# Full pre-norm block (paged causal latent attention and top-2 MoE) as one raw Bass kernel with hand-placed semaphores

A Trainium2 kernel in raw Bass, reviewed for correctness before it was run.

## The reference

~~~python
import numpy as np
import jax
import jax.numpy as jnp
def _softmax(x, axis=-1):
    return jax.nn.softmax(x, axis=axis)
def _gelu(x):
    return jax.nn.gelu(x, approximate=True)
def _silu(x):
    return jax.nn.silu(x)
def _sigmoid(x):
    return jax.nn.sigmoid(x)
def _layernorm(x, axis=-1, eps=1e-05):
    m = jnp.mean(x, axis=axis, keepdims=True)
    v = jnp.var(x, axis=axis, keepdims=True)
    return (x - m) / jnp.sqrt(v + eps)
def _scatter_add(tgt, idx, src, axis=0):
    return tgt.at[idx].add(src)
def _segment_sum(src, seg, n):
    return jax.ops.segment_sum(src, seg, n)
kernel_name = 'mk_seq_preln_d1_jaxref_r8_678c91'
def setup_inputs(seed: int=0):
    np.random.seed(seed)
    _w = jnp.asarray
    def _L0_attn_setup():
        import jax, jax.numpy as jnp
        import numpy as np
        N_HEAD = 16
        PAGE_SIZE = 32
        ROPE_THETA = 10000.0
        def _rope_tables(T, D, dtype):
            inv = 1.0 / ROPE_THETA ** (np.arange(0, D, 2, dtype=np.float32) / D)
            ang = np.outer(np.arange(T, dtype=np.float32), inv)
            return (jnp.asarray(np.cos(ang), dtype), jnp.asarray(np.sin(ang), dtype))
        def _apply_rope(x, cos, sin):
            x1 = x[..., 0::2]
            x2 = x[..., 1::2]
            c = cos[None, :, None, :]
            s = sin[None, :, None, :]
            out = jnp.stack([x1 * c - x2 * s, x1 * s + x2 * c], axis=-1)
            return out.reshape(x.shape)
        key = jax.random.key(seed)
        ks = jax.random.split(key, 6)
        B, T, E = (2, 256, 128)
        L = E // 2
        sc = lambda fan: 1.0 / np.sqrt(fan)
        return {'x': jax.random.normal(ks[0], (B, T, E), jnp.float32), 'wq': jax.random.normal(ks[1], (E, E), jnp.float32) * sc(E), 'w_down': jax.random.normal(ks[2], (E, L), jnp.float32) * sc(E), 'wk_up': jax.random.normal(ks[3], (L, E), jnp.float32) * sc(L), 'wv_up': jax.random.normal(ks[4], (L, E), jnp.float32) * sc(L), 'wo': jax.random.normal(ks[5], (E, E), jnp.float32) * sc(E)}
    _L0_attn_in = _L0_attn_setup()
    def _L0_ffn_setup():
        import jax, jax.numpy as jnp
        import numpy as np
        TOP_K = 2
        NUM_EXPERTS = 8
        DIM = 128
        HIDDEN = 352
        BS, SLEN = (2, 128)
        def _grouped_ffn(x, w1, w2, w3, counts):
            num_experts = w1.shape[0]
            ends = jnp.cumsum(counts)
            starts = ends - counts
            t = jnp.arange(x.shape[0])
            out = jnp.zeros((x.shape[0], w2.shape[-1]), x.dtype)
            for e in range(num_experts):
                m = ((t >= starts[e]) & (t < ends[e])).astype(x.dtype)[:, None]
                xe = x * m
                h = jax.nn.silu(xe @ w1[e]) * (xe @ w3[e])
                out = out + h @ w2[e] * m
            return out
        key = jax.random.key(seed)
        k = jax.random.split(key, 5)
        std = 0.02
        return {'x': jax.random.normal(k[0], (BS, SLEN, DIM), jnp.float32), 'gate_w': jax.random.normal(k[1], (NUM_EXPERTS, DIM), jnp.float32) * std, 'expert_bias': jnp.zeros((NUM_EXPERTS,), jnp.float32), 'w1': jax.random.normal(k[2], (NUM_EXPERTS, DIM, HIDDEN), jnp.float32) * std, 'w2': jax.random.normal(k[3], (NUM_EXPERTS, HIDDEN, DIM), jnp.float32) * std, 'w3': jax.random.normal(k[4], (NUM_EXPERTS, DIM, HIDDEN), jnp.float32) * std}
    _L0_ffn_in = _L0_ffn_setup()
    _d = {'L0_attn_x': _L0_attn_in['x'], 'L0_attn_wq': _L0_attn_in['wq'], 'L0_attn_w_down': _L0_attn_in['w_down'], 'L0_attn_wk_up': _L0_attn_in['wk_up'], 'L0_attn_wv_up': _L0_attn_in['wv_up'], 'L0_attn_wo': _L0_attn_in['wo'], 'L0_ffn_gate_w': _L0_ffn_in['gate_w'], 'L0_ffn_expert_bias': _L0_ffn_in['expert_bias'], 'L0_ffn_w1': _L0_ffn_in['w1'], 'L0_ffn_w2': _L0_ffn_in['w2'], 'L0_ffn_w3': _L0_ffn_in['w3']}
    _x0 = _d['L0_attn_x']
    _d['L0_attn_x'] = jax.random.normal(jax.random.fold_in(jax.random.key(seed), 1), (4, 512, 128), dtype=_x0.dtype)
    del _x0
    return _d
def reference(L0_attn_x, L0_attn_wq, L0_attn_w_down, L0_attn_wk_up, L0_attn_wv_up, L0_attn_wo, L0_ffn_gate_w, L0_ffn_expert_bias, L0_ffn_w1, L0_ffn_w2, L0_ffn_w3):
    def _L0_attn_ref(x, wq, w_down, wk_up, wv_up, wo):
        import jax, jax.numpy as jnp
        import numpy as np
        N_HEAD = 16
        PAGE_SIZE = 32
        ROPE_THETA = 10000.0
        def _rope_tables(T, D, dtype):
            inv = 1.0 / ROPE_THETA ** (np.arange(0, D, 2, dtype=np.float32) / D)
            ang = np.outer(np.arange(T, dtype=np.float32), inv)
            return (jnp.asarray(np.cos(ang), dtype), jnp.asarray(np.sin(ang), dtype))
        def _apply_rope(x, cos, sin):
            x1 = x[..., 0::2]
            x2 = x[..., 1::2]
            c = cos[None, :, None, :]
            s = sin[None, :, None, :]
            out = jnp.stack([x1 * c - x2 * s, x1 * s + x2 * c], axis=-1)
            return out.reshape(x.shape)
        B, T, E = x.shape
        H = N_HEAD
        D = E // H
        q = (x @ wq).reshape(B, T, H, D)
        lat = x @ w_down
        k = (lat @ wk_up).reshape(B, T, H, D)
        v = (lat @ wv_up).reshape(B, T, H, D)
        cos, sin = _rope_tables(T, D, x.dtype)
        q = _apply_rope(q, cos, sin)
        k = _apply_rope(k, cos, sin)
        scale = 1.0 / jnp.sqrt(jnp.asarray(D, x.dtype))
        scores = jnp.einsum('bqhd,bkhd->bhqk', q, k) * scale
        pages = jnp.arange(T) // PAGE_SIZE
        allowed = pages[None, :] <= pages[:, None]
        scores = jnp.where(allowed[None, None], scores, jnp.finfo(scores.dtype).min)
        attn = jax.nn.softmax(scores, axis=-1)
        out = jnp.einsum('bhqk,bkhd->bqhd', attn, v).reshape(B, T, E)
        return out @ wo
    def _L0_ffn_ref(x, gate_w, expert_bias, w1, w2, w3):
        import jax, jax.numpy as jnp
        import numpy as np
        TOP_K = 2
        NUM_EXPERTS = 8
        DIM = 128
        HIDDEN = 352
        BS, SLEN = (2, 128)
        def _grouped_ffn(x, w1, w2, w3, counts):
            num_experts = w1.shape[0]
            ends = jnp.cumsum(counts)
            starts = ends - counts
            t = jnp.arange(x.shape[0])
            out = jnp.zeros((x.shape[0], w2.shape[-1]), x.dtype)
            for e in range(num_experts):
                m = ((t >= starts[e]) & (t < ends[e])).astype(x.dtype)[:, None]
                xe = x * m
                h = jax.nn.silu(xe @ w1[e]) * (xe @ w3[e])
                out = out + h @ w2[e] * m
            return out
        bs, slen, dim = x.shape
        num_experts = gate_w.shape[0]
        xf = x.reshape(bs * slen, dim)
        scores = jax.nn.softmax((xf @ gate_w.T).astype(jnp.float32), axis=-1)
        _, sel = jax.lax.top_k(scores + expert_bias, TOP_K)
        top_scores = jnp.take_along_axis(scores, sel, axis=1).reshape(-1)
        sel_flat = sel.reshape(-1)
        counts = jnp.zeros((num_experts,), jnp.int32).at[sel_flat].add(1)
        order = jnp.argsort(sel_flat, stable=True)
        top_scores_sorted = top_scores[order]
        token_idx = order // TOP_K
        routed = xf[token_idx] * top_scores_sorted[:, None].astype(xf.dtype)
        routed_out = _grouped_ffn(routed, w1, w2, w3, counts)
        out = jnp.zeros_like(xf).at[token_idx].add(routed_out)
        return out.reshape(bs, slen, dim)
    x = L0_attn_x
    x = x + _L0_attn_ref(_layernorm(x, axis=-1), L0_attn_wq, L0_attn_w_down, L0_attn_wk_up, L0_attn_wv_up, L0_attn_wo)
    x = x + _L0_ffn_ref(_layernorm(x, axis=-1), L0_ffn_gate_w, L0_ffn_expert_bias, L0_ffn_w1, L0_ffn_w2, L0_ffn_w3)
    return x
_drawn_inputs = setup_inputs
def setup_inputs(seed=0):
    import zlib
    import numpy as np
    out = dict(_drawn_inputs(seed))
    spreads = {'L0_ffn_expert_bias': (0.0, 0.8)}
    factors = {'L0_ffn_gate_w': 8.0, 'L0_ffn_w1': 8.0, 'L0_ffn_w2': 8.0, 'L0_ffn_w3': 8.0}
    for name, (base, spread) in spreads.items():
        noise = np.random.default_rng([zlib.crc32(name.encode()), seed]).standard_normal(out[name].shape)
        drawn = base * np.exp(spread * noise) if base else spread * noise
        out[name] = jnp.asarray(drawn.astype(out[name].dtype))
    for name, factor in factors.items():
        out[name] = (out[name] * factor).astype(out[name].dtype)
    return out
~~~

## The kernel

A first version; none has passed the check yet.

The kernel computes the whole layer on one core: layer norm, rotary attention with a page mask, output projection and residual, then a second norm, top-2 routing and eight experts. Rotated queries and keys are split into three bf16 parts and stacked on partitions with mask and shift rows, so one bf16 matmul gives fp32-grade, masked, max-shifted scores. Row maxima of one sequence are interleaved with scores and values of the previous one. The MoE runs every expert on every token tile with zero weight for unselected experts, and its buffers reuse the dead stack area.

~~~python
from contextlib import ExitStack
import numpy as np
import concourse.bass as bass
from concourse import mybir
F32 = mybir.dt.float32
BF16 = mybir.dt.bfloat16
U32 = mybir.dt.uint32
ALU = mybir.AluOpType
ACT = mybir.ActivationFunctionType
AXX = mybir.AxisListType.X
P = 128
NB, T, E = 4, 512, 128
H = 16
D = E // H
L = E // 2
PAGE = 32
NPAGE = T // PAGE
QT = T // P
NT = NB * QT
EPS = 1e-5
SCALE = 1.0 / float(np.sqrt(D))
PARTS = 3
MASK_ROW = PARTS * PARTS * D
SHIFT_ROW = MASK_ROW + NPAGE
ROWS = SHIFT_ROW + PARTS
BIG = 2.0 ** 126
SR = PARTS * H * QT // 2
HG = 4
NHG = H // HG
AUG = 32
NE, HID = 8, 352
HJ = [(0, 128), (128, 128), (256, 96)]
MAX_UNITS = ([(3, h, 1) for h in range(H)] + [(2, h, 1) for h in range(H)]
             + [(1, h, 2) for h in range(0, H, 2)] + [(0, h, 4) for h in range(0, H, 4)])
NMU = len(MAX_UNITS)
NG = NHG * QT
NPAIR = 2 * NG
def constants():
    bf = mybir.dt.np(BF16)
    inv = 1.0 / 10000.0 ** (np.arange(0, D, 2, dtype=np.float32) / D)
    ang = np.outer(np.arange(T, dtype=np.float32), inv)
    cos, sin = np.cos(ang).astype(np.float32).T, np.sin(ang).astype(np.float32).T
    rope = np.empty((D, H, 2, T), np.float32)
    for d in range(D):
        rope[d, :, 0] = cos[d // 2]
        rope[d, :, 1] = sin[d // 2] if d % 2 else -sin[d // 2]
    page = np.arange(T) // PAGE
    rows = np.arange(NPAGE)[:, None]
    k_rows = np.concatenate([(page[None] == rows), np.ones((PARTS, T))]).astype(np.float32)
    q_rows = np.where(page[None] < rows, -BIG, 0.0).astype(np.float32)
    return {
        "c_rope": rope.reshape(P, 2 * T),
        "c_krows": k_rows.astype(bf),
        "c_qrows": q_rows.astype(bf),
        "c_eye": np.eye(P, dtype=np.float32),
        "c_eye16": np.eye(P).astype(bf),
        "c_expert": np.tile(np.arange(NE, dtype=np.float32), (P, 1)),
    }
def build_block(nc, x, wq, w_down, wk_up, wv_up, wo, gate_w, expert_bias, w1, w2, w3, out,
                c_rope, c_krows, c_qrows, c_eye, c_eye16, c_expert):
    ds = bass.ds
    with ExitStack() as ctx:
        def sb(name, shape, dt=F32):
            return ctx.enter_context(nc.sbuf_tensor(name, shape, dt))
        def ps(name, shape, dt=F32):
            return ctx.enter_context(nc.psum_tensor(name, shape, dt))
        def sem(name):
            return ctx.enter_context(nc.semaphore(name))
        parts_dram = nc.dram_tensor("parts_dram", (NB, 2, PARTS, P, T), BF16, kind="Internal").ap()
        shift_dram = nc.dram_tensor("shift_dram", (NB, PARTS * H * QT, P), BF16, kind="Internal").ap()
        heads_dram = nc.dram_tensor("heads_dram", (NB, NHG * P, T), F32, kind="Internal").ap()
        stack = sb("stack", [P, 2, NB, H * T], BF16)
        q_stack, k_stack = stack[:, 0], stack[:, 1]
        x_sb = sb("x_sb", [P, NT, E])
        numer = sb("numer", [P, NT * E])
        v_all = sb("v_all", [P, NT, E])
        v_aug = sb("v_aug", [P, QT, H, AUG])
        work = sb("work", [P, 8 * T])
        rope = sb("rope", [P, 2, T])
        parts = sb("parts", [P, 2, PARTS, T], BF16)
        xT = sb("xT", [P, T])
        heads_sb = sb("heads_sb", [P, 2, T])
        w_raw = sb("w_raw", [P, 4, E])
        wd_sb = sb("wd_sb", [P, L])
        wdT = sb("wdT", [L, E])
        w_proj = sb("w_proj", [P, 5, E])
        eye = sb("eye", [P, P])
        eye16 = sb("eye16", [P, P], BF16)
        stats = sb("stats", [P, NT, 6])
        moments = sb("moments", [P, NT, 2])
        rstd = sb("rstd", [P, NT])
        negmax = sb("negmax", [P, H * QT])
        shift_rest = sb("shift_rest", [P, H * QT])
        shift = sb("shift", [P, PARTS, H * QT], BF16)
        shiftT = sb("shiftT", [SR, 2, P], BF16)
        gw_sb = sb("gw_sb", [NE, E])
        gwT = sb("gwT", [P, NE])
        bias_sb = sb("bias_sb", [P, NE])
        expert_no = sb("expert_no", [P, NE])
        rot = work[:, 0:4 * T].rearrange("p (w k t) -> p w k t", w=2, k=2)
        rotated = work[:, 4 * T:6 * T].rearrange("p (w t) -> p w t", w=2)
        rest = work[:, 6 * T:8 * T].rearrange("p (w t) -> p w t", w=2)
        prob = work[:, :].rearrange("p (s g t) -> p s g t", s=2, g=HG)
        area = stack[:, :, :, :].rearrange("p w b n -> p (w b n)").bitcast(F32)
        SEQ = H * T // 2
        denom = area[:, 0:NB * T]
        w13 = area[:, NB * T:NB * T + NE * 2 * HID].rearrange("p (e w n) -> p e w n", e=NE, w=2)
        assert NB * T + NE * 2 * HID <= 2 * SEQ
        k_area = area[:, NB * SEQ:]
        w2_sb = k_area[:, 0:NE * 3 * E].rearrange("p (e j n) -> p e j n", e=NE, j=3)
        assert NE * 3 * E <= SEQ
        xn = numer[:, 0:QT * E].rearrange("p (t e) -> p t e", e=E)
        xn2 = v_all
        xn2T = k_area[:, SEQ:SEQ + NT * P]
        route = k_area[:, SEQ + NT * P:SEQ + NT * P + 12 * NT * NE].rearrange("p (k t e) -> p k t e", k=12, t=NT)
        assert NT * P + 12 * NT * NE <= SEQ
        weight = route[:, 11].rearrange("p t e -> p (t e)")
        gate = work[:, 0:2 * HID].rearrange("p (s n) -> p s n", s=2)
        hid = work[:, 2 * HID:4 * HID].rearrange("p (s n) -> p s n", s=2)
        hidT = work[:, 4 * HID:4 * HID + 6 * P].rearrange("p (s n) -> p s n", s=2)
        stage = work[:, 4 * HID + 6 * P:4 * HID + 8 * P].rearrange("p (s n) -> p s n", s=2)
        y_sb = work[:, 4 * HID + 8 * P:4 * HID + 10 * P].rearrange("p (s n) -> p s n", s=2)
        assert 4 * HID + 10 * P <= 8 * T
        ps_a = ps("ps_a", [P, 2, T])
        ps_b = ps("ps_b", [P, 4, T])
        ps_o = ps("ps_o", [P, T])
        ps_m = ps("ps_m", [P, T])
        ps_b2 = ps_b[:, :, :].rearrange("p (s w) t -> p s w t", s=2)
        shiftT_ps = ps_m[0:SR, 0:P].bitcast(BF16).rearrange("p (k q) -> p k q", k=2)
        shift_cols = shift[:, :, :].rearrange("p k c -> p (k c)")
        x_loaded = [sem(f"x_loaded{b}") for b in range(NB)]
        w_loaded = sem("w_loaded")
        c_loaded = sem("c_loaded")
        rows_loaded = sem("rows_loaded")
        stats_done, moments_done, var_done = sem("stats_done"), sem("moments_done"), sem("var_done")
        std_done, rstd_done, xn_ready = sem("std_done"), sem("rstd_done"), sem("xn_ready")
        wdT_ps, wdT_done, wkv_ps, w_ready = sem("wdT_ps"), sem("wdT_done"), sem("wkv_ps"), sem("w_ready")
        xT_ps, xT_copied = sem("xT_ps"), sem("xT_copied")
        proj_done, rope_read = sem("proj_done"), sem("rope_read")
        v_ps, v_copied = sem("v_ps"), sem("v_copied")
        rope_added = [sem("q_rotated"), sem("k_rotated")]
        split_step = sem("split_step")
        parts_ready = [sem("q_parts_ready"), sem("k_parts_ready")]
        parts_saved = [sem("q_parts_saved"), sem("k_parts_saved")]
        stack_loaded = sem("stack_loaded")
        max_scores, max_read = sem("max_scores"), sem("max_read")
        shift_step, shift_ready = sem("shift_step"), sem("shift_ready")
        shiftT_done, shiftT_copied = sem("shiftT_done"), sem("shiftT_copied")
        shift_saved, shift_loaded = sem("shift_saved"), sem("shift_loaded")
        aug_filled, v_aug_ready = sem("aug_filled"), sem("v_aug_ready")
        scores_ready, exp_done, pv_done = sem("scores_ready"), sem("exp_done"), sem("pv_done")
        heads_copied = sem("heads_copied")
        heads_saved = [sem("heads_saved0"), sem("heads_saved1")]
        sums_loaded = [sem(f"sums_loaded{b}") for b in range(NB)]
        w13_loaded, w2_loaded, g_loaded = sem("w13_loaded"), sem("w2_loaded"), sem("g_loaded")
        inv_done, normed, wo_done, x2_ready = sem("inv_done"), sem("normed"), sem("wo_done"), sem("x2_ready")
        stats2_done, moments2_done, var2_done = sem("stats2_done"), sem("moments2_done"), sem("var2_done")
        std2_done, rstd2_done, xn2_ready = sem("std2_done"), sem("rstd2_done"), sem("xn2_ready")
        gwT_ps, gwT_done = sem("gwT_ps"), sem("gwT_done")
        xn2T_ps, xn2T_copied, logits_done = sem("xn2T_ps"), sem("xn2T_copied"), sem("logits_done")
        route_step, gate_exp = sem("route_step"), sem("gate_exp")
        staged = [sem("staged0"), sem("staged1")]
        up_done, gate_done, hid_done = sem("up_done"), sem("gate_done"), sem("hid_done")
        hidT_ps, hidT_copied, hidT_copied2, down_done = sem("hidT_ps"), sem("hidT_copied"), sem("hidT_copied2"), sem("down_done")
        y_ready = sem("y_ready")
        y_saved = [sem("y_saved0"), sem("y_saved1")]
        block = ctx.enter_context(nc.Block())
        x_tiles = x.rearrange("b (t p) e -> p (b t) e", p=P)
        out_tiles = out.rearrange("b (t p) e -> p (b t) e", p=P)
        @block.sync
        def _(sp):
            for b in range(NB):
                sp.dma_start(x_sb[:, QT * b:QT * (b + 1), :], x_tiles[:, QT * b:QT * (b + 1), :]).then_inc(x_loaded[b], 16)
            for b in range(NB):
                sp.dma_start(q_stack[MASK_ROW:SHIFT_ROW, b, :].rearrange("p (h t) -> p h t", h=H),
                             c_qrows.unsqueeze(1).to_broadcast([NPAGE, H, T])).then_inc(rows_loaded, 16)
                sp.dma_start(k_stack[MASK_ROW:ROWS, b, :].rearrange("p (h t) -> p h t", h=H),
                             c_krows.unsqueeze(1).to_broadcast([NPAGE + PARTS, H, T])).then_inc(rows_loaded, 16)
            with sp.Fori(0, NB) as b:
                for w in range(2):
                    sp.wait_ge(parts_ready[w], b + 1)
                    sp.dma_start(parts_dram[b, w].rearrange("k p t -> p k t"), parts[:, w]).then_inc(parts_saved[w], 16)
                sp.wait_ge(stack_loaded, b * STACK_DMAS)
                for w in range(2):
                    sp.wait_ge(parts_saved[w], b * 16 + 16)
                    rows = parts_dram[b, w].rearrange("k (d h) t -> k d (h t)", d=D)
                    for k in range(PARTS):
                        r0 = PARTS * D * k
                        if w == 0:
                            for j in range(PARTS):
                                sp.dma_start(q_stack[r0 + D * j:r0 + D * (j + 1), b, :], rows[k]).then_inc(stack_loaded, 16)
                        else:
                            sp.dma_start(k_stack[r0:r0 + PARTS * D, b, :],
                                         rows.rearrange("k d n -> (k d) n")).then_inc(stack_loaded, 16)
            def load_shift(b):
                sp.wait_ge(shiftT_copied, b + 1)
                sp.dma_start(shift_dram[b].rearrange("(k c) q -> c k q", k=2), shiftT[:]).then_inc(shift_saved, 16)
                sp.wait_ge(shift_saved, b * 16 + 16)
                sp.dma_start(q_stack[SHIFT_ROW:ROWS, b, :], shift_dram[b].rearrange("(k c) q -> k (c q)", k=PARTS)).then_inc(shift_loaded, 16)
            def save_heads(b):
                for hg in range(NHG):
                    sp.wait_ge(heads_copied, b * NHG + hg + 1)
                    sp.dma_start(heads_dram[b, hg * P:(hg + 1) * P, :], heads_sb[:, hg % 2, :]).then_inc(heads_saved[hg % 2], 16)
            load_shift(0)
            with sp.Fori(1, NB) as b:
                save_heads(b - 1)
                load_shift(b)
            save_heads(NB - 1)
            for b in range(NB):
                for s in range(2):
                    sp.wait_ge(heads_saved[s], 16 * 2 * (b + 1))
                rows = heads_dram[b].rearrange("(h r) t -> h r t", r=AUG)
                if b == 0:
                    sp.wait_ge(pv_done, NG)
                for h in range(H):
                    sp.dma_start(numer[h * D:(h + 1) * D, b * T:(b + 1) * T], rows[h, 0:D, :]).then_inc(sums_loaded[b], 16)
                    sp.dma_start(denom[h * D:(h + 1) * D, b * T:(b + 1) * T], rows[h, D:2 * D, :]).then_inc(sums_loaded[b], 16)
            with sp.Fori(0, NT // 2) as tp:
                for s in range(2):
                    sp.wait_ge(y_ready, tp * 2 + s + 1)
                    sp.dma_start(out_tiles[:, ds(tp * 2 + s, 1), :], y_sb[:, s:s + 1, :]).then_inc(y_saved[s], 16)
            for s in range(2):
                sp.wait_ge(y_saved[s], 16 * NT // 2)
        @block.gpsimd
        def _(pool):
            nc.gpsimd.memset(v_aug[:, :, :, D:2 * D], 1.0).then_inc(aug_filled, 1)
            nc.gpsimd.memset(v_aug[:, :, :, 2 * D:AUG], 0.0).then_inc(aug_filled, 1)
            with pool.Fori(0, NB) as b:
                for w in range(2):
                    step = b * 8 + 4 * w
                    pool.wait_ge(rope_read, b * 4 + 2 * (w + 1))
                    pool.wait_ge(split_step, step)
                    nc.gpsimd.tensor_tensor(rotated[:, w], rot[:, w, 0], rot[:, w, 1], ALU.add).then_inc(split_step, 1)
                    pool.wait_ge(parts_saved[w], b * 16)
                    nc.gpsimd.tensor_tensor(parts[:, w, 0], rot[:, w, 0], rot[:, w, 1], ALU.add).then_inc(rope_added[w], 1)
                    pool.wait_ge(rope_added[w], b + 1)
                    pool.wait_ge(split_step, step + 1)
                    nc.gpsimd.tensor_tensor(rest[:, w], rotated[:, w], parts[:, w, 0], ALU.subtract).then_inc(split_step, 1)
                    nc.gpsimd.tensor_tensor(parts[:, w, 1], rotated[:, w], parts[:, w, 0], ALU.subtract).then_inc(split_step, 1)
                    pool.wait_ge(split_step, step + 3)
                    nc.gpsimd.tensor_tensor(parts[:, w, 2], rest[:, w], parts[:, w, 1], ALU.subtract).then_inc(split_step, 1)
                    pool.wait_ge(split_step, step + 4)
                    pool.sem_inc(parts_ready[w], 1)
            with pool.Fori(0, NB) as b:
                pool.wait_ge(v_copied, b + 1)
                pool.wait_ge(pv_done, b * NG)
                pool.wait_ge(aug_filled, 2)
                nc.gpsimd.tensor_copy(v_aug[:, :, :, 0:D],
                                      v_all[:, ds(b * QT, QT), :].rearrange("p t (h d) -> p t h d", h=H)).then_inc(v_aug_ready, 1)
            pool.wait_ge(rstd2_done, 1)
            pool.wait_ge(moments2_done, NT)
            for t in range(NT):
                nc.gpsimd.tensor_scalar(xn2[:, t], x_sb[:, t], moments[:, t, 0:1], rstd[:, t:t + 1],
                                        ALU.subtract, ALU.mult).then_inc(xn2_ready, 1)
            pool.wait_ge(xn2T_copied, NB)
            with pool.Fori(0, NT // 2) as tp:
                for s in range(2):
                    pool.wait_ge(up_done, tp * 16)
                    nc.gpsimd.tensor_copy(stage[:, s, :], xn2T[:, ds(tp * 2 * P + s * P, P)]).then_inc(staged[s], 1)
        @block.scalar
        def _(act):
            loads = [(w_raw[:, 0], wq), (wd_sb[:], w_down), (w_raw[0:L, 1], wk_up), (w_raw[0:L, 2], wv_up),
                     (w_raw[:, 3], wo)]
            for dst, src in loads:
                act.dma_start(dst, src).then_inc(w_loaded, 16)
            for dst, src in ((eye[:], c_eye), (eye16[:], c_eye16), (rope[:].rearrange("p k t -> p (k t)"), c_rope),
                             (expert_no[:], c_expert)):
                act.dma_start(dst, src).then_inc(c_loaded, 16)
            act.dma_start(gw_sb[:], gate_w).then_inc(g_loaded, 16)
            act.dma_start(bias_sb[:], expert_bias.unsqueeze(0).to_broadcast([P, NE])).then_inc(g_loaded, 16)
            act.wait_ge(var_done, 1)
            nc.scalar.activation(rstd[:], rstd[:], ACT.Sqrt).then_inc(std_done, 1)
            with act.Fori(0, NB) as b:
                act.wait_ge(xT_ps, b + 1)
                act.wait_ge(v_ps, b)
                nc.scalar.copy(xT[:], ps_o[:]).then_inc(xT_copied, 1)
                act.wait_ge(v_ps, b + 1)
                nc.scalar.copy(v_all[:, ds(b * QT, QT), :].rearrange("p t e -> p (t e)"), ps_a[:, 0]).then_inc(v_copied, 1)
            act.wait_ge(split_step, 8 * NB)
            def copy_heads(b, hg):
                act.wait_ge(pv_done, b * NG + QT * (hg + 1))
                act.wait_ge(heads_saved[hg % 2], b * 32 + 16 * (hg // 2))
                nc.scalar.copy(heads_sb[:, hg % 2, :], ps_o[:]).then_inc(heads_copied, 1)
            with act.Fori(0, NB) as b:
                for hg in range(NHG):
                    for kt in range(QT):
                        g = hg * QT + kt
                        n = T - P * kt
                        act.wait_ge(pv_done, b * NG + max(g - 1, 0))
                        for j in range(2):
                            act.wait_ge(scores_ready, b * NPAIR + 2 * g + j + 1)
                            nc.scalar.activation(prob[:, g % 2, 2 * j:2 * j + 2, 0:n], ps_b2[:, j, :, 0:n], ACT.Exp,
                                                 scale=SCALE).then_inc(exp_done, 1)
                        if kt == 0 and hg > 0:
                            copy_heads(b, hg - 1)
                copy_heads(b, NHG - 1)
            act.wait_ge(pv_done, 2 * NG)
            act.wait_ge(max_read, NB * NMU)
            for e in range(NE):
                act.dma_start(w13[:, e, 0, :], w1[e]).then_inc(w13_loaded, 16)
                act.dma_start(w13[:, e, 1, :], w3[e]).then_inc(w13_loaded, 16)
                for j, (j0, nj) in enumerate(HJ):
                    act.dma_start(w2_sb[0:nj, e, j, :], w2[e, j0:j0 + nj, :]).then_inc(w2_loaded, 16)
            act.wait_ge(var2_done, 1)
            nc.scalar.activation(rstd[:], rstd[:], ACT.Sqrt).then_inc(std2_done, 1)
            for b in range(NB):
                act.wait_ge(xn2T_ps, b + 1)
                nc.scalar.copy(xn2T[:, b * T:(b + 1) * T], ps_b[:, b]).then_inc(xn2T_copied, 1)
            act.wait_ge(route_step, 2)
            nc.scalar.activation(route[:, 2], route[:, 1], ACT.Exp).then_inc(gate_exp, 1)
            act.wait_ge(route_step, ROUTE_STEPS)
            with act.Fori(0, NT // 2) as tp:
                def silu(n):
                    act.wait_ge(up_done, tp * 16 + n + 1)
                    act.wait_ge(hid_done, tp * 16 + max(n - 1, 0))
                    nc.scalar.activation(gate[:, n % 2, :], ps_a[:, n % 2, 0:HID], ACT.Silu,
                                         scale=weight[:, ds(tp * 16 + n, 1)]).then_inc(gate_done, 1)
                def copyT(n):
                    act.wait_ge(hidT_ps, tp * 16 + n + 1)
                    act.wait_ge(down_done, tp * 16 + max(n - 1, 0))
                    nc.scalar.copy(hidT[:, n % 2, 0:2 * P], ps_b[:, 2 + n % 2, 0:2 * P]).then_inc(hidT_copied, 1)
                for n in range(16):
                    silu(n)
                    if n:
                        copyT(n - 1)
                copyT(15)
        @block.vector
        def _(dve):
            def norm_stats(src, stats_done, moments_done, var_done, std_done, rstd_done):
                for t in range(NT):
                    nc.vector.bn_stats(stats[:, t, :], src[:, t, :]).then_inc(stats_done, 1)
                for t in range(NT):
                    dve.wait_ge(stats_done, t + 1)
                    nc.vector.bn_aggr(moments[:, t, :], stats[:, t, :]).then_inc(moments_done, 1)
                dve.wait_ge(moments_done, NT)
                nc.vector.tensor_scalar(rstd[:], moments[:, :, 1], EPS, None, ALU.add).then_inc(var_done, 1)
                dve.wait_ge(std_done, 1)
                nc.vector.reciprocal(rstd[:], rstd[:]).then_inc(rstd_done, 1)
            for b in range(NB):
                dve.wait_ge(x_loaded[b], 16)
            norm_stats(x_sb, stats_done, moments_done, var_done, std_done, rstd_done)
            def permuted(i, src):
                v = src.rearrange("p (h i two) -> p i two h", i=D // 2, two=2)
                own = w_proj[:, i].rearrange("p (i two h) -> p i two h", i=D // 2, two=2)
                swapped = w_proj[:, i + 1].rearrange("p (i two h) -> p i two h", i=D // 2, two=2)
                for c in range(2):
                    nc.vector.tensor_copy(own[:, :, c], v[:, :, c]).then_inc(w_ready, 1)
                    nc.vector.tensor_copy(swapped[:, :, c], v[:, :, 1 - c]).then_inc(w_ready, 1)
            dve.wait_ge(w_loaded, 16 * 5)
            permuted(0, w_raw[:, 0])
            dve.wait_ge(wdT_ps, 1)
            nc.vector.tensor_copy(wdT[:], ps_m[0:L, 0:E]).then_inc(wdT_done, 1)
            dve.wait_ge(wkv_ps, 1)
            permuted(2, ps_m[:, 0:E])
            nc.vector.tensor_copy(w_proj[:, 4], ps_m[:, E:2 * E]).then_inc(w_ready, 1)
            dve.wait_ge(c_loaded, 16 * 4)
            def rotate(b, w):
                dve.wait_ge(rope_added[w], b)
                for c in range(2):
                    dve.wait_ge(proj_done, b * 4 + 2 * w + c + 1)
                    nc.vector.tensor_tensor(rot[:, w, c], ps_b[:, 2 * w + c], rope[:, c], ALU.mult).then_inc(rope_read, 1)
            def normalise(b):
                dve.wait_ge(xT_ps, b)
                for j in range(QT):
                    t = b * QT + j
                    nc.vector.tensor_scalar(xn[:, j], x_sb[:, ds(t, 1), :].rearrange("p a e -> p (a e)"),
                                            moments[:, ds(t, 1), 0], rstd[:, ds(t, 1)],
                                            ALU.subtract, ALU.mult).then_inc(xn_ready, 1)
            dve.wait_ge(rstd_done, 1)
            normalise(0)
            with dve.Fori(0, NB - 1) as b:
                rotate(b, 0)
                normalise(b + 1)
                rotate(b, 1)
            rotate(NB - 1, 0)
            rotate(NB - 1, 1)
            with dve.Fori(0, NB) as b:
                dve.wait_ge(shift_step, b * 4)
                m3 = negmax[:, :].rearrange("p (h q) -> p q h", q=QT)
                for n, (qt, h, nh) in enumerate(MAX_UNITS):
                    keys = P * (qt + 1)
                    dve.wait_ge(max_scores, b * NMU + n + 1)
                    nc.vector.tensor_reduce(m3[:, qt, h:h + nh],
                                            ps_a[:, n % 2, 0:nh * keys].rearrange("p (a k) -> p a k", a=nh),
                                            AXX, ALU.max, negate=True).then_inc(max_read, 1)
                dve.wait_ge(max_read, b * NMU + NMU)
                dve.wait_ge(shiftT_done, b)
                nc.vector.tensor_copy(shift[:, 0], negmax[:]).then_inc(shift_step, 1)
                dve.wait_ge(shift_step, b * 4 + 1)
                nc.vector.tensor_tensor(shift_rest[:], negmax[:], shift[:, 0], ALU.subtract).then_inc(shift_step, 1)
                dve.wait_ge(shift_step, b * 4 + 2)
                nc.vector.tensor_copy(shift[:, 1], shift_rest[:]).then_inc(shift_step, 1)
                dve.wait_ge(shift_step, b * 4 + 3)
                nc.vector.tensor_tensor(shift[:, 2], shift_rest[:], shift[:, 1], ALU.subtract).then_inc(shift_step, 1)
                dve.wait_ge(shiftT_done, b + 1)
                dve.wait_ge(shift_saved, b * 16)
                nc.vector.tensor_copy(shiftT[:], shiftT_ps).then_inc(shiftT_copied, 1)
            for b in range(NB):
                cols = slice(b * T, (b + 1) * T)
                dve.wait_ge(sums_loaded[b], 16 * 2 * H)
                nc.vector.reciprocal(denom[:, cols], denom[:, cols]).then_inc(inv_done, 1)
                dve.wait_ge(inv_done, b + 1)
                nc.vector.tensor_tensor(numer[:, cols], numer[:, cols], denom[:, cols], ALU.mult).then_inc(normed, 1)
            for b in range(NB):
                xb = x_sb[:, QT * b:QT * (b + 1), :].rearrange("p t e -> p (t e)")
                dve.wait_ge(wo_done, b + 1)
                nc.vector.tensor_tensor(xb, ps_b[:, b], xb, ALU.add).then_inc(x2_ready, 1)
            dve.wait_ge(x2_ready, NB)
            norm_stats(x_sb, stats2_done, moments2_done, var2_done, std2_done, rstd2_done)
            dve.wait_ge(gwT_ps, 1)
            nc.vector.tensor_copy(gwT[:], ps_m[:, 0:NE]).then_inc(gwT_done, 1)
            step = [0]
            def routed(instruction):
                step[0] += 1
                instruction.then_inc(route_step, 1)
                dve.wait_ge(route_step, step[0])
            logits = ps_a[:, 0, 0:NT * NE].rearrange("p (t e) -> p t e", e=NE)
            probs, biased, top, chosen = route[:, 3], route[:, 4], route[:, 5], route[:, 6]
            number = route[:, 7]
            col = route[:, 0, :, 0:1]
            over = lambda a: a.to_broadcast([P, NT, NE])
            dve.wait_ge(logits_done, 1)
            routed(nc.vector.tensor_reduce(route[:, 0, :, 0], logits, AXX, ALU.max))
            routed(nc.vector.tensor_tensor(route[:, 1], logits, over(col), ALU.subtract))
            dve.wait_ge(gate_exp, 1)
            routed(nc.vector.tensor_reduce(route[:, 0, :, 1], route[:, 2], AXX, ALU.add))
            routed(nc.vector.reciprocal(route[:, 0, :, 2], route[:, 0, :, 1]))
            routed(nc.vector.tensor_tensor(probs, route[:, 2], over(route[:, 0, :, 2:3]), ALU.mult))
            routed(nc.vector.tensor_tensor(biased, probs, bias_sb[:].unsqueeze(1).to_broadcast([P, NT, NE]), ALU.add))
            for t in range(NT):
                routed(nc.vector.max(top[:, t], biased[:, t]))
            for t in range(NT):
                routed(nc.vector.max_index(chosen[:, t].bitcast(U32), top[:, t], biased[:, t]))
            routed(nc.vector.tensor_copy(number, chosen.bitcast(U32)))
            for k in range(2):
                routed(nc.vector.tensor_tensor(route[:, 8 + k], expert_no[:].unsqueeze(1).to_broadcast([P, NT, NE]),
                                               over(number[:, :, k:k + 1]), ALU.is_equal))
            routed(nc.vector.tensor_tensor(route[:, 10], route[:, 8], route[:, 9], ALU.add))
            routed(nc.vector.tensor_tensor(route[:, 11], route[:, 10], probs, ALU.mult))
            assert step[0] == ROUTE_STEPS, step[0]
            with dve.Fori(0, NT // 2) as tp:
                def product(n):
                    dve.wait_ge(gate_done, tp * 16 + n + 1)
                    dve.wait_ge(hidT_ps, tp * 16 + max(n - 1, 0))
                    nc.vector.scalar_tensor_tensor(hid[:, n % 2, :], ps_b[:, n % 2, 0:HID],
                                                   weight[:, ds(tp * 16 + n, 1)], gate[:, n % 2, :],
                                                   ALU.mult, ALU.mult).then_inc(hid_done, 1)
                def copyT(n):
                    dve.wait_ge(hidT_copied, tp * 16 + n + 1)
                    dve.wait_ge(down_done, tp * 16 + max(n - 1, 0))
                    nc.vector.tensor_copy(hidT[0:HJ[2][1], n % 2, 2 * P:3 * P], ps_b[0:HJ[2][1], 2 + n % 2, 2 * P:3 * P]).then_inc(hidT_copied2, 1)
                def result(s):
                    dve.wait_ge(down_done, tp * 16 + 8 * (s + 1))
                    dve.wait_ge(y_saved[s], tp * 16)
                    bank = (ps_o, ps_m)[s]
                    nc.vector.tensor_tensor(y_sb[:, s, :], bank[:, 0:E], x_sb[:, ds(tp * 2 + s, 1), :].rearrange("p a e -> p (a e)"),
                                            ALU.add).then_inc(y_ready, 1)
                for n in range(16):
                    product(n)
                    if n:
                        copyT(n - 1)
                    if n == 10:
                        result(0)
                copyT(15)
                result(1)
        @block.tensor
        def _(pe):
            pe.wait_ge(w_loaded, 16 * 5)
            pe.wait_ge(c_loaded, 16 * 4)
            nc.tensor.transpose(ps_m[0:L, 0:E], wd_sb[:], eye[:]).then_inc(wdT_ps, 1)
            pe.wait_ge(wdT_done, 1)
            nc.tensor.matmul(ps_m[:, 0:E], wdT[:], w_raw[0:L, 1], start=True, stop=True)
            nc.tensor.matmul(ps_m[:, E:2 * E], wdT[:], w_raw[0:L, 2], start=True, stop=True).then_inc(wkv_ps, 1)
            pe.wait_ge(w_ready, 9)
            with pe.Fori(0, NB) as b:
                pe.wait_ge(xn_ready, b * QT + QT)
                pe.wait_ge(xT_copied, b)
                for j in range(QT):
                    last = nc.tensor.transpose(ps_o[:, j * P:(j + 1) * P], xn[:, j, :], eye[:])
                last.then_inc(xT_ps, 1)
                pe.wait_ge(xT_copied, b + 1)
                pe.wait_ge(rope_read, b * 4)
                for i in range(4):
                    nc.tensor.matmul(ps_b[:, i], w_proj[:, i], xT[:], start=True, stop=True).then_inc(proj_done, 1)
                pe.wait_ge(v_copied, b)
                for j in range(QT):
                    last = nc.tensor.matmul(ps_a[:, 0, j * P:(j + 1) * P], xT[:, j * P:(j + 1) * P], w_proj[:, 4], start=True, stop=True)
                last.then_inc(v_ps, 1)
            def qs(b, h, t0, n, rows):
                return q_stack[0:rows, b, h * T + t0:h * T + t0 + n]
            def ks(b, h, t0, n, rows):
                return k_stack[0:rows, b, h * T + t0:h * T + t0 + n]
            def max_unit(b, n):
                qt, h0, nh = MAX_UNITS[n]
                keys = P * (qt + 1)
                if n == 0:
                    pe.wait_ge(stack_loaded, b * STACK_DMAS + STACK_DMAS)
                if n >= 2:
                    pe.wait_ge(max_read, b * NMU + n - 1)
                elif n == 0:
                    pe.wait_ge(max_read, b * NMU)
                for a in range(nh):
                    last = nc.tensor.matmul(ps_a[:, n % 2, a * keys:(a + 1) * keys], qs(b, h0 + a, qt * P, P, SHIFT_ROW),
                                            ks(b, h0 + a, 0, keys, SHIFT_ROW), start=True, stop=True)
                last.then_inc(max_scores, 1)
            def transpose_shift(b):
                pe.wait_ge(shift_step, b * 4 + 4)
                pe.wait_ge(shiftT_copied, b)
                for k in range(2):
                    last = nc.tensor.transpose(shiftT_ps[:, k, :], shift_cols[:, k * SR:(k + 1) * SR], eye16[:])
                last.then_inc(shiftT_done, 1)
            def scores(b, g, j):
                hg, kt = divmod(g, QT)
                if g == 0 and j == 0:
                    pe.wait_ge(shift_loaded, b * 16 + 16)
                u = 2 * g + j
                pe.wait_ge(exp_done, b * NPAIR + max(u - 1, 0))
                for a in range(2):
                    h = HG * hg + 2 * j + a
                    last = nc.tensor.matmul(ps_b2[:, j, a, 0:T - kt * P], ks(b, h, kt * P, P, ROWS),
                                            qs(b, h, kt * P, T - kt * P, ROWS), start=True, stop=True)
                last.then_inc(scores_ready, 1)
            def values(b, g):
                hg, kt = divmod(g, QT)
                pe.wait_ge(exp_done, b * NPAIR + 2 * g + 2)
                if g == 0:
                    pe.wait_ge(v_aug_ready, b + 1)
                if kt == 0:
                    pe.wait_ge(heads_copied, b * NHG + hg)
                for a in range(HG):
                    last = nc.tensor.matmul(ps_o[a * AUG:(a + 1) * AUG, kt * P:T], v_aug[:, kt, HG * hg + a, :],
                                            prob[:, g % 2, a, 0:T - kt * P], start=kt == 0, stop=kt == QT - 1)
                last.then_inc(pv_done, 1)
            pe.wait_ge(rows_loaded, 16 * 2 * NB)
            pe.wait_ge(rope_read, 4 * NB)
            pe.wait_ge(v_copied, NB)
            for n in range(NMU):
                max_unit(0, n)
            transpose_shift(0)
            with pe.Fori(1, NB) as b:
                n = 0
                for g in range(NG):
                    want = min(NMU, 6 + (NMU - 6) * g // (NG - 1))
                    for j in range(2):
                        mid = want if j else (n + want) // 2
                        while n < mid:
                            max_unit(b, n)
                            n += 1
                        scores(b - 1, g, j)
                    if g:
                        values(b - 1, g - 1)
                values(b - 1, NG - 1)
                transpose_shift(b)
            for g in range(NG):
                for j in range(2):
                    scores(NB - 1, g, j)
                if g:
                    values(NB - 1, g - 1)
            values(NB - 1, NG - 1)
            pe.wait_ge(exp_done, NB * NPAIR)
            for b in range(NB):
                pe.wait_ge(normed, b + 1)
                for j in range(QT):
                    last = nc.tensor.matmul(ps_b[:, b, j * P:(j + 1) * P], numer[:, (b * QT + j) * P:(b * QT + j + 1) * P],
                                            w_raw[:, 3], start=True, stop=True)
                last.then_inc(wo_done, 1)
            pe.wait_ge(g_loaded, 32)
            pe.wait_ge(shiftT_copied, NB)
            nc.tensor.transpose(ps_m[:, 0:NE], gw_sb[:], eye[0:NE, 0:NE]).then_inc(gwT_ps, 1)
            pe.wait_ge(x2_ready, NB)
            for b in range(NB):
                pe.wait_ge(xn2_ready, QT * (b + 1))
                for j in range(QT):
                    last = nc.tensor.transpose(ps_b[:, b, j * P:(j + 1) * P], xn2[:, b * QT + j, :], eye[:])
                last.then_inc(xn2T_ps, 1)
            pe.wait_ge(gwT_done, 1)
            pe.wait_ge(max_read, NB * NMU)
            for t in range(NT):
                if t % QT == 0:
                    pe.wait_ge(xn2T_copied, t // QT + 1)
                last = nc.tensor.matmul(ps_a[:, 0, t * NE:(t + 1) * NE], xn2T[:, t * P:(t + 1) * P], gwT[:], start=True, stop=True)
            last.then_inc(logits_done, 1)
            pe.wait_ge(w13_loaded, 16 * 2 * NE)
            pe.wait_ge(w2_loaded, 16 * 3 * NE)
            pe.wait_ge(route_step, 2)
            pe.wait_ge(heads_copied, NB * NHG)
            with pe.Fori(0, NT // 2) as tp:
                def up(n):
                    s, e = divmod(n, NE)
                    if e == 0:
                        pe.wait_ge(staged[s], tp + 1)
                    pe.wait_ge(gate_done, tp * 16 + max(n - 1, 0))
                    pe.wait_ge(hid_done, tp * 16 + max(n - 1, 0))
                    nc.tensor.matmul(ps_a[:, n % 2, 0:HID], stage[:, s, :], w13[:, e, 0, :], start=True, stop=True)
                    nc.tensor.matmul(ps_b[:, n % 2, 0:HID], stage[:, s, :], w13[:, e, 1, :], start=True, stop=True).then_inc(up_done, 1)
                def turn(n):
                    pe.wait_ge(hid_done, tp * 16 + n + 1)
                    pe.wait_ge(hidT_copied, tp * 16 + max(n - 1, 0))
                    pe.wait_ge(hidT_copied2, tp * 16 + max(n - 1, 0))
                    for j, (j0, nj) in enumerate(HJ):
                        last = nc.tensor.transpose(ps_b[0:nj, 2 + n % 2, j * P:(j + 1) * P], hid[:, n % 2, j0:j0 + nj], eye[:])
                    last.then_inc(hidT_ps, 1)
                def down(n):
                    s, e = divmod(n, NE)
                    if e == 0:
                        pe.wait_ge(y_ready, tp * 2)
                    pe.wait_ge(hidT_copied, tp * 16 + n + 1)
                    pe.wait_ge(hidT_copied2, tp * 16 + n + 1)
                    bank = (ps_o, ps_m)[s]
                    for j, (j0, nj) in enumerate(HJ):
                        last = nc.tensor.matmul(bank[:, 0:E], hidT[0:nj, n % 2, j * P:(j + 1) * P], w2_sb[0:nj, e, j, :],
                                                start=(e == 0 and j == 0), stop=(e == NE - 1 and j == 2))
                    last.then_inc(down_done, 1)
                for n in range(18):
                    if n < 16:
                        up(n)
                    if 1 <= n < 17:
                        turn(n - 1)
                    if n >= 2:
                        down(n - 2)
ROUTE_STEPS = 11 + 2 * NT
STACK_DMAS = 16 * (PARTS * PARTS + PARTS)
_INS = ["L0_attn_x", "L0_attn_wq", "L0_attn_w_down", "L0_attn_wk_up", "L0_attn_wv_up", "L0_attn_wo",
        "L0_ffn_gate_w", "L0_ffn_expert_bias", "L0_ffn_w1", "L0_ffn_w2", "L0_ffn_w3"]
def kernel(**inputs):
    import concourse.bacc as bacc
    from concourse.bass_utils import run_bass_kernel_spmd
    nc = bacc.Bacc("TRN2", target_bir_lowering=False, num_devices=1)
    arrays, args = {}, []
    for name in _INS:
        a = np.ascontiguousarray(inputs[name])
        arrays[name] = a
        args.append(nc.dram_tensor(name, a.shape, mybir.dt.from_np(a.dtype), kind="ExternalInput").ap())
    out = nc.dram_tensor("out", (NB, T, E), F32, kind="ExternalOutput").ap()
    consts = {}
    for name, a in constants().items():
        arrays[name] = a
        consts[name] = nc.dram_tensor(name, a.shape, mybir.dt.from_np(a.dtype), kind="ExternalInput").ap()
    build_block(nc, *args, out, **consts)
    r = run_bass_kernel_spmd(nc, [arrays], core_ids=[0])
    return r.results[0]["out"]
~~~

## The check

The check is the build for the chip, then a run in the instruction-level simulator with its race detector on. The run must end, and the outputs must be finite and agree with the reference within bounds. The ways it can end:

A. it passes
B. a data race: two accesses to the same memory (SBUF, PSUM or DRAM) that nothing orders, a PSUM bank conflict among them
C. a semaphore race: a wait that different increments can meet, or an increment or clear that is not ordered with a wait and can change what the wait sees
D. deadlock or hang: instructions wait on each other for ever, whether the build finds the cycle, the simulator stops, or the run times out
E. NaN or inf turns up in an output or on the way
F. wrong values: finite, but they differ from the reference by more than the check allows
G. a read of memory that was never written or still holds another tile's data, or an access out of bounds
H. the build refuses the kernel: no space, an operand or instruction that the hardware rules do not allow, or a check of the builder such as low-precision accumulation
I. the chip stops the program with an error

## The review, before the run

**Space.** SBUF sums to about 205,300 bytes per partition, of which `stack` is 131,072. The Trainium skill's SBUF page gives about 208 KiB usable, so it fits. PSUM is 2+4+1+1 = 8 banks.

**Projection loop.**
- `xn` is rewritten only after `dve.wait_ge(xT_ps, b)`.
- `xT` is rewritten only after `act.wait_ge(v_ps, b)`, and `ps_b` only after `rope_read` reaches `b * 4`.
- `rot` is rewritten after `rope_added[w]`, which sits on Pool's second reader. The first reader is earlier in the same queue.
- `split_step` gains 4 per (b, w), matching `step = b * 8 + 4 * w`. Each same-engine read-after-write on Pool has a wait.

**Stack.** Nine q and three k DMAs give 12·16 = 192 = `STACK_DMAS`. SP waits for `b * STACK_DMAS` before it issues the next batch, so batches cannot satisfy each other's waits. Rows 0–72, 72–88 and 88–91 are all written. The q part k against k part j layout gives all nine products.

**Maxima.** There are 16+16+8+4 = 44 units. `max_read >= b*NMU + n - 1` means unit n-2 has been read, which is right for two banks. The interleave reaches 44 at g = 15. `negmax` and `shift` are guarded by `shift_step` and `shiftT_done`.

**Scores and values.**
- Writing pair u waits for `exp_done` of u-1 pairs, so u-2 has been consumed.
- `prob[g % 2]` waits for `pv_done` of g-1.
- `copy_heads(hg-1)` comes after the exponentials of the next group's first tile. PE issues `scores(4)` before `values(3)`, and `values(4)` waits for `heads_copied`, so there is no cycle.
- The four column groups of `ps_o` are separate quadrants. By the skill's PSUM page their `first_mm` clears do not touch each other.
- SP runs `save_heads(b-1)` before `load_shift(b)`. ACT's wait on `heads_saved` is therefore served before PE needs the next shift. Each of those semaphores has one DMA in flight.

**Reused stack area.**
- `denom` and `w13` occupy f32 columns 0–7680 of q sequences 0 and 1. `w2_sb` is in k sequence 0; `xn2T` and `route` are in k sequence 1. They do not overlap.
- Writers follow `pv_done`, or a PE result that comes after the last stack read.
- `bias_sb` has no direct wait on DVE, but `gwT_ps` follows PE's `g_loaded` wait.

**Routing.** The steps are 6+16+16+1+2+2 = 43 = `ROUTE_STEPS`. Weights use the unbiased probabilities and enter both the Silu input and the w3 product, as in the reference. A zero weight gives exactly zero.

**MoE loop.**
- Each two-slot buffer (`ps_a`, `ps_b` 0/1, `ps_b` 2/3, `gate`, `hid`, `hidT`) waits for the n-2 consumer through a count of n-1, plus 16 per trip.
- ACT and DVE both read bank `2 + n % 2`, but DVE waits for `hidT_copied`, so they never read it together.
- `result(0)` at n = 10 needs `down(7)`, which PE issues at step 9. It reads `ps_o` while PE fills `ps_m`.
- `stage` waits for all 16 `up_done` of the previous trip. `y_sb` waits for `y_saved`.

**Numerics.** At most one mask row fires per score, so -2^126 stays finite and its exponential is 0. Every query has an allowed key in its own tile. The three-way split keeps fp32 precision, and the top-2 gaps should exceed fp32 error.

**Least trusted.** The register-offset per-partition scalars, `moments[:, ds(t, 1), 0]` and `scale=weight[:, ds(tp * 16 + n, 1)]`, depend on the builder accepting dynamic pointer operands. The second doubt is the value group: its last `stop` covers only columns 384–512 while ACT reads all 512. The skill says `last_mm` has no effect, so this should be harmless. The synchronisation itself closes everywhere.

Chances: A 0.62, B 0.09, C 0.04, D 0.03, E 0.02, F 0.06, G 0.02, H 0.11, I 0.01.

Forecast: A.

## The result

The version passed the check.

## Why

The build accepted the kernel and the simulated run met every condition of the check. No earlier version and no run with a part removed is shown. The reasons below are therefore read from the code, and each slip is not run.

**MoE double buffers.** `up(n)` writes slot `n % 2` of `ps_a` and `ps_b` after `gate_done` and `hid_done` reach `tp * 16 + max(n - 1, 0)`. A count of n-1 within the trip means unit n-2 is consumed. For n = 0 and n = 1 the target is `tp * 16`, which covers the whole previous trip. In PE's own order both waits are already met: `turn(n - 2)` one step earlier, or `turn(15)` of the previous trip, has waited for the same `hid_done` count, and each product waits for its own `gate_done`. So a target one smaller in `up` alone would change nothing here; without the waits in `turn`, it would let PE overwrite a bank that Silu or the product still reads.

**The shared transpose bank.** ACT copies columns 0 to 256 of bank `2 + n % 2`, and DVE copies the rest from the same bank, in three of the same quadrants. `dve.wait_ge(hidT_copied, tp * 16 + n + 1)` puts DVE after ACT. Without it the two reads could meet in one bank, although their columns are disjoint.

**Stack loads.** Twelve DMAs per sequence share `stack_loaded`, which gains 192 per sequence. `sp.wait_ge(stack_loaded, b * STACK_DMAS)` stops the next batch until the last one is complete. With that wait, no completion of batch b+1 can help meet PE's wait for batch b. `heads_saved` and `y_saved` are split by slot, and the write into each slot waits for that slot's previous save.

**Heads in `ps_o`.** `values` with `kt == 0` waits for `heads_copied`. The copy stands in ACT's queue after the exponentials of the next group's first tile. Suppose it stood after the third tile instead. For the first group boundary, PE's code would have `values(4)` waiting for the first head copy. ACT's code would have the g = 6 exponential ahead of that copy, waiting for `pv_done` of 5, which `values(4)` supplies. Neither could move.

**Reused stack area.** `denom` and `w13` end at f32 column 7680, inside q sequences 0 and 1 (8192 columns). `w2_sb` takes 3072 of the 4096 columns of k sequence 0. `xn2T` and `route` take 3584 of k sequence 1. SP loads `denom` after issuing the saves of all heads, the last of which waits for the last `heads_copied`. ACT's last `copy_heads` has already waited for all 64 `pv_done` increments, so its later `pv_done` wait for 32 is already met. `max_read` of all 176 units closes the other reader.

**Routing.** Each `routed` step is followed by its own wait, and the 43 steps match `ROUTE_STEPS`. Selection uses `biased` while `weight` uses `probs`, as in the reference. The weight scales both the Silu input and the w3 product, because the reference scales tokens before the expert. Scaling only the output would have given wrong values.

**Mask and shift.** `-BIG` is -2^126, exact in bf16 and finite. Its product with a zero key row is 0. An infinity in the same place would give NaN against those zeros. The keys' mask rows are one-hot by page, so at most one mask term enters a score.

The builder also accepted the register-offset per-partition scalars, `moments[:, ds(t, 1), 0]` and `scale=weight[:, ds(tp * 16 + n, 1)]`. The narrower `stop` of the value group did no harm in the simulator.

The evidence does not settle how close the outputs came to the bounds, how wide the gaps behind the top-2 choice are, or which of the other waits are redundant.

## On a chip

The Trainium skill, "ScalarE: Activation LUTs", reports measured errors of up to 165 ULP for `exp` on inputs in [1, 2), and both the softmax weights and the top-2 choice depend on `exp`. Whether any token's second and third biased scores lie close enough for that to change an expert rests on nothing shown. Timing on a chip is not shown either.

## The review in hindsight

The forecast was right. What decided it was the counting across trips: "Each two-slot buffer [...] waits for the n-2 consumer through a count of n-1, plus 16 per trip", together with 192 for `STACK_DMAS`, 44 maximum units and 43 routing steps. It also tested the queue order around `copy_heads` for a cycle instead of assuming there was none.

Its two named doubts were fair. Neither the dynamic scalar operands nor the short `stop` could be closed from the kernel's text alone. The run closed the first for this builder and the second for this simulator.

Two places were thinner than the rest. "the top-2 gaps should exceed fp32 error" is a hope with no number behind it. "Writers follow `pv_done`, or a PE result that comes after the last stack read" quotes no line. Naming the last `copy_heads`, whose wait covers every `pv_done`, would have closed most of that claim.

## What to carry to other kernels

In a raw kernel with two-slot buffers inside a loop, write each wait target as "all earlier trips plus units consumed", and check the first two units of a trip separately from the rest. Where several DMAs share one semaphore, wait only for the full total and hold back the next batch until it arrives; otherwise give each slot its own semaphore, with one DMA in flight on it. Where two engines read one PSUM bank and quadrant, order them even if their columns are disjoint. When a large buffer is reused, compare column ranges against its old parts and name the last reader of each.
